# Routing logits, rstd and the router weight's logit reordered between the Pool and Vector engines, with the low-part x split mostly moved to Vector

A Trainium2 kernel in raw Bass, reviewed for correctness before it was run.

## The reference

~~~python
import numpy as np
import jax
import jax.numpy as jnp
def _softmax(x, axis=-1):
    return jax.nn.softmax(x, axis=axis)
def _gelu(x):
    return jax.nn.gelu(x, approximate=True)
def _silu(x):
    return jax.nn.silu(x)
def _sigmoid(x):
    return jax.nn.sigmoid(x)
def _layernorm(x, axis=-1, eps=1e-05):
    m = jnp.mean(x, axis=axis, keepdims=True)
    v = jnp.var(x, axis=axis, keepdims=True)
    return (x - m) / jnp.sqrt(v + eps)
def _scatter_add(tgt, idx, src, axis=0):
    return tgt.at[idx].add(src)
def _segment_sum(src, seg, n):
    return jax.ops.segment_sum(src, seg, n)
kernel_name = 'mk_seq_postln_d1_jaxref_r4_0efc3c'
def setup_inputs(seed: int=0):
    np.random.seed(seed)
    _w = jnp.asarray
    def _L0_attn_setup():
        import jax, jax.numpy as jnp
        import numpy as np
        key = jax.random.key(seed)
        ks = jax.random.split(key, 6)
        B, T, D, N = (8, 1024, 256, 16)
        s = 0.02
        return {'x': jax.random.normal(ks[0], (B, T, D), jnp.float32), 'Wd': jax.random.normal(ks[1], (D, D), jnp.float32) * s, 'bd': jnp.zeros((D,), jnp.float32), 'Wb': jax.random.normal(ks[2], (D, N), jnp.float32) * s, 'bb': jnp.zeros((N,), jnp.float32), 'Wc': jax.random.normal(ks[3], (D, N), jnp.float32) * s, 'bc': jnp.zeros((N,), jnp.float32), 'Wo': jax.random.normal(ks[4], (D, D), jnp.float32) * s, 'bo': jnp.zeros((D,), jnp.float32), 'A': jax.random.normal(ks[5], (D, N), jnp.float32) * 0.01}
    _L0_attn_in = _L0_attn_setup()
    def _L0_ffn_setup():
        import jax, jax.numpy as jnp
        import numpy as np
        B, S, H, I, E = (2, 1024, 256, 128, 8)
        key = jax.random.key(seed)
        ks = jax.random.split(key, 5)
        scale_h = 1.0 / np.sqrt(H)
        scale_i = 1.0 / np.sqrt(I)
        return {'hidden_states': jax.random.normal(ks[0], (B, S, H), dtype=jnp.float32), 'gate_w': jax.random.normal(ks[1], (E, H), dtype=jnp.float32) * scale_h, 'w_gate': jax.random.normal(ks[2], (E, I, H), dtype=jnp.float32) * scale_h, 'w_up': jax.random.normal(ks[3], (E, I, H), dtype=jnp.float32) * scale_h, 'w_down': jax.random.normal(ks[4], (E, H, I), dtype=jnp.float32) * scale_i}
    _L0_ffn_in = _L0_ffn_setup()
    _d = {'L0_attn_x': _L0_attn_in['x'], 'L0_attn_Wd': _L0_attn_in['Wd'], 'L0_attn_bd': _L0_attn_in['bd'], 'L0_attn_Wb': _L0_attn_in['Wb'], 'L0_attn_bb': _L0_attn_in['bb'], 'L0_attn_Wc': _L0_attn_in['Wc'], 'L0_attn_bc': _L0_attn_in['bc'], 'L0_attn_Wo': _L0_attn_in['Wo'], 'L0_attn_bo': _L0_attn_in['bo'], 'L0_attn_A': _L0_attn_in['A'], 'L0_ffn_gate_w': _L0_ffn_in['gate_w'], 'L0_ffn_w_gate': _L0_ffn_in['w_gate'], 'L0_ffn_w_up': _L0_ffn_in['w_up'], 'L0_ffn_w_down': _L0_ffn_in['w_down']}
    _x0 = _d['L0_attn_x']
    _d['L0_attn_x'] = jax.random.normal(jax.random.fold_in(jax.random.key(seed), 1), (4, 1024, 256), dtype=_x0.dtype)
    del _x0
    return _d
def reference(L0_attn_x, L0_attn_Wd, L0_attn_bd, L0_attn_Wb, L0_attn_bb, L0_attn_Wc, L0_attn_bc, L0_attn_Wo, L0_attn_bo, L0_attn_A, L0_ffn_gate_w, L0_ffn_w_gate, L0_ffn_w_up, L0_ffn_w_down):
    def _L0_attn_ref(x, Wd, bd, Wb, bb, Wc, bc, Wo, bo, A):
        import jax, jax.numpy as jnp
        import numpy as np
        delta = jax.nn.softplus(x @ Wd + bd)
        dbar = jnp.mean(delta, axis=-1, keepdims=True)
        Bt = x @ Wb + bb
        Ct = x @ Wc + bc
        sA = jax.nn.sigmoid(jnp.mean(A, axis=0))
        a = 1.0 - dbar
        b = dbar * Bt * sA
        def step(h, ab):
            at, bt = ab
            h = h * at + bt
            return (h, h)
        h0 = jnp.zeros((x.shape[0], A.shape[1]), x.dtype)
        _, hs = jax.lax.scan(step, h0, (jnp.swapaxes(a, 0, 1), jnp.swapaxes(b, 0, 1)))
        hs = jnp.swapaxes(hs, 0, 1)
        y = jnp.sum(hs * Ct, axis=-1, keepdims=True) * x
        return y @ Wo + bo
    def _L0_ffn_ref(hidden_states, gate_w, w_gate, w_up, w_down):
        import jax, jax.numpy as jnp
        import numpy as np
        B, S, H, I, E = (2, 1024, 256, 128, 8)
        b, s, h = hidden_states.shape
        x = hidden_states.reshape(-1, h)
        logits = x @ gate_w.T
        top_v = jnp.max(logits, axis=-1)
        sel = jnp.argmax(logits, axis=-1)
        rw = jax.nn.sigmoid(top_v)
        out = jnp.zeros_like(x)
        n_exp = gate_w.shape[0]
        for e in range(n_exp):
            mask = (sel == e).astype(x.dtype)
            xs = x * (rw * mask)[:, None]
            g = xs @ w_gate[e].T
            u = xs @ w_up[e].T
            out = out + u * jax.nn.silu(g) @ w_down[e].T
        return out.reshape(b, s, h)
    x = L0_attn_x
    x = _layernorm(x + _L0_attn_ref(x, L0_attn_Wd, L0_attn_bd, L0_attn_Wb, L0_attn_bb, L0_attn_Wc, L0_attn_bc, L0_attn_Wo, L0_attn_bo, L0_attn_A), axis=-1)
    x = _layernorm(x + _L0_ffn_ref(x, L0_ffn_gate_w, L0_ffn_w_gate, L0_ffn_w_up, L0_ffn_w_down), axis=-1)
    return x
_drawn_inputs = setup_inputs
def setup_inputs(seed=0):
    import zlib
    import numpy as np
    out = dict(_drawn_inputs(seed))
    spreads = {'L0_attn_bd': (0.0, 0.1),
     'L0_attn_bb': (0.0, 0.1),
     'L0_attn_bc': (0.0, 0.1),
     'L0_attn_bo': (0.0, 0.1)}
    factors = {}
    for name, (base, spread) in spreads.items():
        noise = np.random.default_rng([zlib.crc32(name.encode()), seed]).standard_normal(out[name].shape)
        drawn = base * np.exp(spread * noise) if base else spread * noise
        out[name] = jnp.asarray(drawn.astype(out[name].dtype))
    for name, factor in factors.items():
        out[name] = (out[name] * factor).astype(out[name].dtype)
    return out
~~~

## The kernel before

This version passed the check below.

Parts that the change does not touch are left out, as marked.

~~~python
import concourse.bass as bass
from concourse import mybir
from contextlib import ExitStack
class Step:
    def __init__(self, turn, c, ring):
        self.turn, self.c, self.ring = turn, c, ring
        self.n = turn * ring + c
        self.slot = c % ring
        self.round = turn + c // ring
    def plus(self, d):
        return Step(self.turn, self.c + d, self.ring)
    def within(self, lo, hi):
        return not isinstance(self.n, int) or lo <= self.n < hi
def run_steps(engine, body, first, loop_from, loop_to, last, ring):
    for n in range(first, loop_from):
        body(Step(0, n, ring))
    if loop_to > loop_from:
        with engine.Fori(0, (loop_to - loop_from) // ring) as turn:
            for u in range(ring):
                body(Step(turn, loop_from + u, ring))
    for n in range(loop_to, last):
        body(Step(0, n, ring))
def wait(engine, sem, value):
    if not isinstance(value, int) or value > 0:
        engine.wait_ge(sem, value)
def ssm_attention_then_top1_moe(nc: bass.Bass, x, xt, wdbc, wo, gate_pack, bias_rows, bo, a_tiled, wgu, wdn, out):
    fp32, fp32r, i32 = mybir.dt.float32, mybir.dt.float32r, mybir.dt.int32
    ALU = mybir.AluOpType
    ACT = mybir.ActivationFunctionType
    X_AXIS = mybir.AxisListType.X
    P = 128
    NB, T, D = x.shape
    N = (wdbc.shape[1] - D) // 2
    E = wgu.shape[1]
    F = wdn.shape[1]
    KC = D // P
    CH = T // P
    TILES = CH * NB
    TOK = NB * T
    Q = NB * N
    ZS = D + 2 * N + 2 * E
    G0 = D + 2 * N
    ROW = D + 2
    ST = TILES + E - 1
    EPS = 1e-5
    NO_TOKEN = 1 << 20
    REGION = TILES + 1
    R1, R2 = 2, 8
    R3 = 4
    RES_LAG, STD_LAG, LN_LAG, OUT_LAG = 4, 5, 6, 7
    ctx = ExitStack()
    with ctx:
        def sb(name, shape, dt=fp32):
            return ctx.enter_context(nc.sbuf_tensor(name, shape, dt))
        def sem(name):
            return ctx.enter_context(nc.semaphore(name))
# ... lines 57 to 74 left out
        tile_no, tile_no_i = sb("tile_no", [1, ST]), sb("tile_no_i", [1, ST], i32)
        minus_half = sb("minus_half", [P, NB])
        empty_row = sb("empty_row", [P, ROW])
        w_gu, w_dn = sb("w_gu", [P, E, KC, 2 * F]), sb("w_dn", [P, E, D])
# ... lines 79 to 90 left out
        stats, mv = sb("stats", [P, R1, NB, 6]), sb("mv", [P, R1, NB, 2])
        var_eps = sb("var_eps", [P, R1, NB])
        lg1, lg2, lg3 = (sb(n, [P, R1, NB, E]) for n in ("lg1", "lg2", "lg3"))
        rstd, nmr = sb("rstd", [P, R1, NB]), sb("nmr", [P, R1, NB])
        logits = sb("logits", [P, R1, NB, E])
        rows = sb("rows", [P, R1, NB, ROW])
        top, pick, candidates = sb("top", [P, R1, NB]), sb("pick", [P, R1, NB]), sb("candidates", [P, R1, NB, E])
        picked = sb("picked", [P, R1, 1 + NB, E], fp32r)
        place, dest_f, dest = sb("place", [P, R1, NB, E]), sb("dest_f", [P, R1, NB]), sb("dest", [P, R1, NB], i32)
        rw_t, rw_e, rw_1 = (sb(n, [P, R1, NB]) for n in ("rw_t", "rw_e", "rw_1"))
        ends_i, tiles_i, tiles_f, tiles_in, gap = (sb("ends_i", [P, E], i32), sb("tiles_i", [P, E], i32), sb("tiles_f", [P, E]),
                                                   sb("tiles_in", [P, E]), sb("gap", [P, E]))
# ... lines 103 to 113 left out
        ps = ctx.enter_context(nc.psum_tensor("ps", [P, 8, 512], fp32))
        sorted_rows = nc.dram_tensor("sorted_rows", ((E * REGION + 1) * P, ROW), fp32).ap()
        token_col = D + 1
        RANKS = 64
# ... lines 118 to 120 left out
        consts_ready, empty_ready, empty_stored = sem("consts_ready"), sem("empty_ready"), sem("empty_stored")
        setup_mm, setup_dve, setup_act = sem("setup_mm"), sem("setup_dve"), sem("setup_act")
        xh_ready, xl_ready, xbo_ready = sem("xh_ready"), sem("xl_ready"), sem("xbo_ready")
        z_ready, wo_ready, z_copied = sem("z_ready"), sem("wo_ready"), sem("z_copied")
        abs_ready, exp_ready, soft_ready = sem("abs_ready"), sem("exp_ready"), sem("soft_ready")
        delta_ready, bcd_ready, bcd_copied = sem("delta_ready"), sem("bcd_ready"), sem("bcd_copied")
        keep_ready, drive_ready, h_ready, hc_ready = sem("keep_ready"), sem("drive_ready"), sem("h_ready"), sem("hc_ready")
        s_ready, s_copied, x1p_ready, stats_ready, mv_ready = sem("s_ready"), sem("s_copied"), sem("x1p_ready"), sem("stats_ready"), sem("mv_ready")
        var_ready, rstd_ready, nmr_ready, norm_ready = sem("var_ready"), sem("rstd_ready"), sem("nmr_ready"), sem("norm_ready")
        lg1_ready, lg2_ready, lg3_ready, logits_ready = sem("lg1_ready"), sem("lg2_ready"), sem("lg3_ready"), sem("logits_ready")
        route_step, top_ready, cand_ready, first_ready, pick_ready = sem("route_step"), sem("top_ready"), sem("cand_ready"), sem("first_ready"), sem("pick_ready")
        onehot_ready, earlier_ready, ranks_ready, place_ready, dest_f_ready, dest_ready = sem("onehot_ready"), sem("earlier_ready"), sem("ranks_ready"), sem("place_ready"), sem("dest_f_ready"), sem("dest_ready")
        rw_t_ready, rw_exp_ready, rw_1_ready, rw_ready, token_ready = sem("rw_t_ready"), sem("rw_exp_ready"), sem("rw_1_ready"), sem("rw_ready"), sem("token_ready")
        rows_scattered = [sem(f"rows_scattered{i}") for i in range(R1)]
        ends_ready, ends_i_ready, expert_ready, source_ready, pads_stored = sem("ends_ready"), sem("ends_i_ready"), sem("expert_ready"), sem("source_ready"), sem("pads_stored")
        fr_loaded = [sem(f"fr_loaded{i}") for i in range(R2)]
        fxt_ready, fxt_copied, gu_ready, silu_ready, hid_ready = sem("fxt_ready"), sem("fxt_copied"), sem("gu_ready"), sem("silu_ready"), sem("hid_ready")
        hidt_ready, hidt_copied, y_ready, x2p_ready, fst_ready, fmv_ready = sem("hidt_ready"), sem("hidt_copied"), sem("y_ready"), sem("x2p_ready"), sem("fst_ready"), sem("fmv_ready")
        tok_ready = sem("tok_ready")
        fve_ready, frs_ready, fnm_ready, fout_ready = sem("fve_ready"), sem("frs_ready"), sem("fnm_ready"), sem("fout_ready")
        out_stored = [sem(f"out_stored{i}") for i in range(R2)]
        LOOP1 = (4, 6)
        LOOP2 = (R2 + OUT_LAG, R2 + OUT_LAG + (ST - 1 - R2 - OUT_LAG) // R2 * R2)
        x_v = x.rearrange("b (c p) d -> c p b d", p=P)
        def pad_regions(engine, experts):
            engine.wait_ge(ends_i_ready, 1)
            for e in experts:
                end = nc.s_assert_within(engine.value_load(ends_i[0:1, e:e + 1]), 0, E * REGION * P,
                                         skip_runtime_bounds_check_because="a region's first row plus at most every token")
                engine.dma_start(sorted_rows[bass.ds(end, P), :], empty_row[:, :]).then_inc(pads_stored, 16)
        def on_idle_pool(k):
            return isinstance(k.n, int) and 0 <= k.n < 4
        def on_idle_vector(k):
            return isinstance(k.n, int) and k.n == CH - 1
        block = ctx.enter_context(nc.Block())
        @block.sync
        def _(sp):
            def load_xt(k):
                wait(sp, xh_ready, k.n - 1)
                wait(sp, xl_ready, k.n - 1)
                sp.dma_start(xts[:, k.slot, :, :], xt[bass.ds(k.n, 1), :, :, :].rearrange("c p k t -> p (c k) t"))\
                  .then_inc(xt_loaded[k.slot], 16)
            def load_x(k):
                wait(sp, xbo_ready, (k.n - 1) * 2)
                sp.dma_start(xr[:, k.slot, :, :], x_v[bass.ds(k.n, 1), :, :, :].rearrange("c p b d -> p (c b) d"))\
                  .then_inc(x_loaded[k.slot], 16)
            def load_moe(k):
                some = bass.ds(k.n * (E // CH), E // CH)
                sp.dma_start(w_gu[:, some, :, :], wgu[:, some, :, :]).then_inc(moe_loaded, 16)
                sp.dma_start(w_dn[:, some, :], wdn[some, :, :].rearrange("e f d -> f e d")).then_inc(moe_loaded, 16)
            def load_chunk(k):
                if k.within(0, CH):
                    load_xt(k)
                    load_x(k)
                load_moe(k.plus(-1))
            load_xt(Step(0, 0, R1))
            sp.dma_start(wz[:, :, 0:G0], wdbc.rearrange("(k p) n -> p k n", p=P)).then_inc(wz_loaded, 16)
            sp.dma_start(wo_f[:, :, :], wo.rearrange("(k p) n -> p k n", p=P)).then_inc(wo_loaded, 16)
            load_x(Step(0, 0, R1))
            run_steps(sp, load_chunk, 1, *LOOP1, CH + 1, R1)
            pad_regions(sp, range(0, E // 2))
            sp.wait_ge(source_ready, 1)
            sp.wait_ge(pads_stored, 16 * E)
# ... lines 184 to 186 left out
            def load_tile(j):
                if not j.within(0, ST):
                    return
                at = nc.s_assert_within(sp.value_load(source[0:1, bass.ds(j.n, 1)]), 0, E * REGION,
                                        skip_runtime_bounds_check_because="a sum of counts, cut off at the tile of empty rows")
# ... lines 192 to 199 left out
        def _(act):
# ... lines 201 to 223 left out
            def normalize(k):
                act.wait_ge(nmr_ready, k.n + 1)
                wait(act, rows_scattered[k.slot], 16 * NB * k.round)
                for b in range(NB):
                    act.activation(rows[:, k.slot, b, 0:D], x1p[:, k.slot, b, :], ACT.Identity,
                                   bias=nmr[:, k.slot, b:b + 1], scale=rstd[:, k.slot, b:b + 1]).then_inc(norm_ready, 1)
            def router_exp(k):
                act.wait_ge(rw_t_ready, k.n + 1)
                wait(act, rw_1_ready, k.n - 1)
                act.activation(rw_e[:, k.slot, :], rw_t[:, k.slot, :], ACT.Exp, scale=-1.0).then_inc(rw_exp_ready, 1)
            def step(k):
                f, ff, p1 = k.plus(1), k.plus(2), k.plus(-1)
                if k.within(0, CH):
                    act.wait_ge(bcd_ready, k.n + 1)
# ... lines 238 to 255 left out
            def ffn_step(t):
                nxt, cur, prev, old = t.plus(1), t, t.plus(-2), t.plus(-LN_LAG)
                if nxt.within(0, ST):
                    act.wait_ge(fxt_ready, nxt.n + 1)
# ... lines 260 to 279 left out
        def _(pool):
# ... lines 281 to 290 left out
            pool.iota(rows[:, :, :, token_col:token_col + 1].bitcast(i32),
                      pattern=[[P, R1], [T, NB], [1, 1]], base=-R1 * P, channel_multiplier=1).then_inc(consts_ready, 1)
            pool.memset(minus_half[:, :], -0.5).then_inc(consts_ready, 1)
            pool.wait_ge(consts_ready, 9)
            pool.affine_select(out=ident[:, :], in_=ident[:, :], compare_op=ALU.not_equal, fill=1.0, base=0,
                               pattern=[[-1, P]], channel_multiplier=1).then_inc(consts_ready, 1)
            pool.affine_select(out=below[:, :], in_=below[:, :], compare_op=ALU.is_gt, fill=0.0, base=0,
                               pattern=[[1, P]], channel_multiplier=-1).then_inc(consts_ready, 1)
            pool.affine_select(out=batch_sel[:, :], in_=batch_sel[:, :], compare_op=ALU.is_ge, fill=0.0, base=0,
                               pattern=[[-N, NB]], channel_multiplier=1).then_inc(consts_ready, 1)
            pool.wait_ge(consts_ready, 12)
            pool.affine_select(out=batch_sel[:, :], in_=batch_sel[:, :], compare_op=ALU.is_ge, fill=0.0, base=N - 1,
                               pattern=[[N, NB]], channel_multiplier=-1).then_inc(consts_ready, 1)
            def spread(v):
                return v.rearrange("p (b a) -> p b a", a=1).broadcast_to([P, NB, E])
            def logits_of_products(k):
                if k.within(0, CH):
                    pool.wait_ge(s_copied, k.n + 1)
                    pool.wait_ge(z_copied, (k.n + 1) * 2)
                    wait(pool, lg2_ready, k.n)
                    pool.tensor_tensor(lg1[:, k.slot, :, :], zs[:, k.slot, :, G0 + E:ZS], spread(s_tok[:, k.slot, :]), ALU.mult).then_inc(lg1_ready, 1)
                    pool.wait_ge(lg1_ready, k.n + 1)
                    wait(pool, logits_ready, k.n - 1)
                    pool.tensor_tensor(lg2[:, k.slot, :, :], lg1[:, k.slot, :, :], zs[:, k.slot, :, G0:G0 + E], ALU.add).then_inc(lg2_ready, 1)
            def split_lo(k):
                pool.wait_ge(xh_ready, k.n + 1)
                pool.tensor_tensor(xl[:, k.slot, :, :], xts[:, k.slot, :, :], xh[:, k.slot, :, :].bitcast(fp32), ALU.subtract)\
                    .then_inc(xl_ready, 1)
            split_lo(Step(0, 0, R1))
            def step(k):
                f, ff, p1, p2 = k.plus(1), k.plus(2), k.plus(-1), k.plus(-2)
                vector_adds_bo = on_idle_vector(f)
                if p1.within(0, CH):
                    pool.wait_ge(var_ready, p1.n + 1)
                    wait(pool, norm_ready, (p1.n - 1) * NB)
                    wait(pool, rw_t_ready, p1.n - 1)
                    wait(pool, cand_ready, p1.n - 1)
                    pool.tensor_tensor(rstd[:, p1.slot, :], var_eps[:, p1.slot, :], minus_half[:, :], ALU.pow)\
                        .then_inc(rstd_ready, 1)
                    pool.tensor_tensor(lg3[:, p1.slot, :, :], gate_sum[:, :].rearrange("p (a e) -> p a e", a=1).broadcast_to([P, NB, E]),
                                       spread(mv[:, p1.slot, :, 0]), ALU.mult).then_inc(lg3_ready, 1)
                    pool.wait_ge(lg3_ready, p1.n + 1)
                    pool.wait_ge(lg2_ready, p1.n + 1)
                    pool.tensor_tensor(logits[:, p1.slot, :, :], lg2[:, p1.slot, :, :], lg3[:, p1.slot, :, :], ALU.subtract)\
                        .then_inc(logits_ready, 1)
                def add_bo(lo, hi):
                    pool.tensor_tensor(xbo[:, f.slot, lo:hi, :], xr[:, f.slot, lo:hi, :],
                                       bo_row[:, :].rearrange("p (a d) -> p a d", a=1).broadcast_to([P, hi - lo, D]), ALU.add)\
                        .then_inc(xbo_ready, 1)
                if on_idle_pool(ff):
                    split_lo(ff)
                if f.within(0, CH) and not vector_adds_bo:
                    pool.wait_ge(x_loaded[f.slot], 16 * (f.round + 1))
                    if isinstance(f.n, int) and f.n == 0:
                        pool.wait_ge(bo_loaded, 16)
                    wait(pool, x1p_ready, (f.n - 1) * NB)
                    add_bo(0, NB // 2)
                if f.within(0, CH):
                    logits_of_products(k)
                if p2.within(0, CH):
                    pool.wait_ge(norm_ready, (p2.n + 1) * NB)
                    pool.wait_ge(rw_ready, p2.n + 1)
                    wait(pool, token_ready, p2.n + 1)
                    pool.wait_ge(dest_ready, p2.n + 1)
                if f.within(0, CH) and not vector_adds_bo:
                    add_bo(NB // 2, NB)
                if p2.within(0, CH):
                    for b in range(NB):
                        pool.indirect_dma_start(sorted_rows[:, :], bass.IndirectOffsetOnAxis(dest[:, p2.slot, b:b + 1], axis=0),
                                                rows[:, p2.slot, b, :], None).then_inc(rows_scattered[p2.slot], 16)
                if not f.within(0, CH):
                    logits_of_products(k)
            run_steps(pool, step, -1, *LOOP1, CH + 2, R1)
            def ffn_step(t):
                std, old = t.plus(-STD_LAG), t.plus(-OUT_LAG)
                if old.within(0, ST):
                    pool.wait_ge(fout_ready, old.n + 1)
                    pool.wait_ge(tok_ready, old.n + 1)
                if std.within(0, ST):
                    r = std.c % R3
                    pool.wait_ge(fve_ready, std.n + 1)
                    wait(pool, fout_ready, std.n + 1 - R3)
                    pool.tensor_tensor(frs[:, r:r + 1], fve[:, r:r + 1], minus_half[:, 0:1], ALU.pow).then_inc(frs_ready, 1)
                if old.within(0, ST):
                    pool.indirect_dma_start(out[:, :], bass.IndirectOffsetOnAxis(token[:, old.slot:old.slot + 1], axis=0),
# ... lines 376 to 379 left out
        def _(dve):
# ... lines 381 to 412 left out
            for kc in range(KC):
                ins = dve.tensor_scalar(bogw[:, kc, :], gwt_f[:, kc, :], bo_col[:, kc:kc + 1], None, ALU.mult)
                ins.then_inc(setup_dve, 1)
            def split_bias(lo, hi):
# ... lines 417 to 439 left out
                dve.wait_ge(z_copied, k.n * 2 + p + 1)
                dve.tensor_scalar(az[:, k.slot, 2 * p:2 * p + 2, :].bitcast(i32), pair.bitcast(i32), 0x7FFFFFFF, None, ALU.bitwise_and)\
                   .then_inc(abs_ready, 1)
            def scan_inputs(k):
                b_t, d_t = bcd[:, k.slot, 0, :], bcd[:, k.slot, 2, :]
                dve.wait_ge(bcd_copied, k.n + 1)
                dve.tensor_scalar(keep_h[:, k.slot, :], d_t, -1.0 / D, 1.0, ALU.mult, ALU.add).then_inc(keep_ready, 1)
                dve.scalar_tensor_tensor(drive[:, k.slot, :], d_t, 1.0 / D, b_t, ALU.mult, ALU.mult).then_inc(drive_ready, 1)
            def scan(k):
                dve.wait_ge(keep_ready, k.n + 1)
                dve.wait_ge(drive_ready, k.n + 1)
                dve.tensor_tensor_scan(hs[:, k.slot, :], keep_h[:, k.slot, :], drive[:, k.slot, :],
                                       hs[:, 1 - k.slot, P - 1:P], ALU.mult, ALU.add).then_inc(h_ready, 1)
            def scan_times_c(k):
                c_t = bcd[:, k.slot, 1, :]
                dve.wait_ge(h_ready, k.n + 1)
                wait(dve, s_ready, k.n - 1)
                dve.tensor_tensor(hc[:, k.slot, :], hs[:, k.slot, :], c_t, ALU.mult).then_inc(hc_ready, 1)
            def copy_s(k):
                dve.wait_ge(s_ready, k.n + 1)
                dve.tensor_copy(s_tok[:, k.slot, :], ps[:, 7, 0:NB]).then_inc(s_copied, 1)
            def residual_stats(k):
                dve.wait_ge(s_copied, k.n + 1)
                dve.wait_ge(xbo_ready, (k.n + 1) * 2)
                wait(dve, norm_ready, (k.n - 1) * NB)
                wait(dve, logits_ready, k.n - 1)
                routing = route(k.plus(-1)) if k.plus(-1).within(0, CH) else [lambda: None] * NB
                for b in range(NB):
                    dve.wait_ge(wo_ready, k.n * NB + b // 2 * 2 + 2)
                    dve.scalar_tensor_tensor(x1p[:, k.slot, b, :], ps[:, 2 + 2 * k.slot + b // 2, b % 2 * D:(b % 2 + 1) * D],
                                             s_tok[:, k.slot, b:b + 1], xbo[:, k.slot, b, :], ALU.mult, ALU.add).then_inc(x1p_ready, 1)
                    routing[b]()
                for b in range(NB):
                    dve.wait_ge(x1p_ready, k.n * NB + b + 1)
                    dve.bn_stats(stats[:, k.slot, b, :], x1p[:, k.slot, b, :]).then_inc(stats_ready, 1)
            def mean_var(k):
                for b in range(NB):
                    dve.bn_aggr(mv[:, k.slot, b, :], stats[:, k.slot, b, :]).then_inc(mv_ready, 1)
            def variance_eps(k):
                dve.wait_ge(mv_ready, (k.n + 1) * NB)
                dve.tensor_scalar(var_eps[:, k.slot, :], mv[:, k.slot, :, 1], EPS, None, ALU.add).then_inc(var_ready, 1)
            def neg_mean_rstd(k):
                dve.wait_ge(rstd_ready, k.n + 1)
                dve.scalar_tensor_tensor(nmr[:, k.slot, :], mv[:, k.slot, :, 0], -1.0, rstd[:, k.slot, :], ALU.mult, ALU.mult)\
                   .then_inc(nmr_ready, 1)
            falls = falling[:, :].rearrange("p (a e) -> p a e", a=1).broadcast_to([P, NB, E])
            def per_expert(v):
                return v.rearrange("p (b a) -> p b a", a=1).broadcast_to([P, NB, E])
            def route_top(k):
                dve.wait_ge(logits_ready, k.n + 1)
                dve.reduce_max(top[:, k.slot, :], logits[:, k.slot, :, :], X_AXIS).then_inc(top_ready, 1)
            def route_cand(k):
                dve.wait_ge(top_ready, k.n + 1)
                dve.tensor_tensor(rw_t[:, k.slot, :], top[:, k.slot, :], rstd[:, k.slot, :], ALU.mult).then_inc(rw_t_ready, 1)
                dve.tensor_tensor(candidates[:, k.slot, :, :], logits[:, k.slot, :, :], per_expert(top[:, k.slot, :]), ALU.is_ge)\
                   .then_inc(cand_ready, 1)
            def route_first(k):
                dve.wait_ge(cand_ready, k.n + 1)
                dve.tensor_tensor(candidates[:, k.slot, :, :], candidates[:, k.slot, :, :], falls, ALU.mult).then_inc(first_ready, 1)
            def route_pick(k):
                dve.wait_ge(first_ready, k.n + 1)
                dve.reduce_max(pick[:, k.slot, :], candidates[:, k.slot, :, :], X_AXIS).then_inc(pick_ready, 1)
            def route_onehot(k):
                dve.wait_ge(pick_ready, k.n + 1)
                wait(dve, ranks_ready, k.n - 1)
                wait(dve, place_ready, k.n - 1)
                dve.tensor_tensor(picked[:, k.slot, 1:1 + NB, :], falls, per_expert(pick[:, k.slot, :]), ALU.is_equal).then_inc(onehot_ready, 1)
            def route(k):
                return [lambda: route_cand(k), lambda: route_first(k), lambda: route_pick(k), lambda: route_onehot(k)]
            def route_earlier(k):
                dve.wait_ge(onehot_ready, k.n + 1)
                wait(dve, ranks_ready, k.n)
                with nc.allow_low_precision(reason="whole numbers below 2048 are exact in float32r"):
                    dve.reduce_sum(picked[:, 1 - k.slot, 0, :], picked[:, k.slot, :, :].bitcast(fp32).rearrange("p b e -> p e b"), X_AXIS)\
                       .then_inc(earlier_ready, 1)
            def router_weight_1(k):
                dve.wait_ge(rw_exp_ready, k.n + 1)
                dve.tensor_scalar_add(rw_1[:, k.slot, :], rw_e[:, k.slot, :], 1.0).then_inc(rw_1_ready, 1)
            def router_weight(k):
                dve.wait_ge(rw_1_ready, k.n + 1)
                wait(dve, rows_scattered[k.slot], 16 * NB * k.round)
                dve.reciprocal(rows[:, k.slot, :, D], rw_1[:, k.slot, :]).then_inc(rw_ready, 1)
                numbers = rows[:, k.slot, :, token_col].bitcast(i32)
                dve.tensor_scalar(numbers, numbers, R1 * P, None, ALU.add).then_inc(token_ready, 1)
            def places(k):
                dve.wait_ge(ranks_ready, k.n + 1)
                wait(dve, dest_f_ready, k.n)
                dve.tensor_tensor(place[:, k.slot, :, :], ps[:, 7, RANKS:RANKS + NB * E].rearrange("p (b e) -> p b e", e=E),
                                  picked[:, k.slot, 1:1 + NB, :].bitcast(fp32), ALU.mult).then_inc(place_ready, 1)
            def destinations(k):
                dve.wait_ge(place_ready, k.n + 1)
                dve.reduce_sum(dest_f[:, k.slot, :], place[:, k.slot, :, :], X_AXIS).then_inc(dest_f_ready, 1)
            def integer_destinations(k):
                dve.wait_ge(dest_f_ready, k.n + 1)
                wait(dve, rows_scattered[k.slot], 16 * NB * k.round)
                dve.tensor_copy(dest[:, k.slot, :], dest_f[:, k.slot, :]).then_inc(dest_ready, 1)
            def split_here(k):
                return k.within(1, CH)
            def add_bo(k):
                dve.wait_ge(x_loaded[k.slot], 16 * (k.round + 1))
                dve.wait_ge(x1p_ready, (k.n - 1) * NB)
                dve.tensor_tensor(xbo[:, k.slot, :, :], xr[:, k.slot, :, :],
                                  bo_row[:, :].rearrange("p (a d) -> p a d", a=1).broadcast_to([P, NB, D]), ALU.add).then_inc(xbo_ready, 2)
            def step(k):
                f, ff, p1, p2 = k.plus(1), k.plus(2), k.plus(-1), k.plus(-2)
                front, back = f.within(0, CH), k.within(0, CH)
                if split_here(ff):
                    split_hi(ff)
                if p2.within(0, CH):
                    places(p2)
                if split_here(ff) and not on_idle_pool(ff):
                    split_lo(ff)
                if on_idle_vector(f):
                    add_bo(f)
                if p2.within(0, CH):
                    destinations(p2)
                if back:
                    scan_inputs(k)
                draining = isinstance(k.n, int) and k.n >= CH - 2
                if p1.within(0, CH) and not draining:
                    neg_mean_rstd(p1)
                if back:
                    scan(k)
                if p2.within(0, CH):
                    integer_destinations(p2)
                if back:
                    scan_times_c(k)
                if p1.within(0, CH) and draining:
                    neg_mean_rstd(p1)
                if front:
                    abs_z(f, 1)
                if back:
                    copy_s(k)
                if front:
                    wait(dve, bcd_ready, f.n - 1)
                    dve.tensor_copy(bcd_tok[:, f.slot, 0:2, :].rearrange("p c (b n) -> p c b n", n=N),
                                    zs[:, f.slot, :, D:G0].rearrange("p b (c n) -> p c b n", n=N)).then_inc(delta_ready, 1)
                if p1.within(0, CH):
                    route_top(p1)
                if back:
                    residual_stats(k)
                elif p1.within(0, CH):
                    for part in route(p1):
                        part()
                if front:
                    dve.wait_ge(soft_ready, (f.n + 1) * 2)
                    dve.tensor_tensor(bcd_tok[:, f.slot, 2, :].rearrange("p (b n) -> p b n", n=N),
                                      relu_sum[:, f.slot, :].rearrange("p (b a) -> p b a", a=1).broadcast_to([P, NB, N]),
                                      ln_sum[:, f.slot, :].rearrange("p (b a) -> p b a", a=1).broadcast_to([P, NB, N]),
                                      ALU.add).then_inc(delta_ready, 1)
                if p1.within(0, CH):
                    route_earlier(p1)
                if isinstance(k.n, int) and k.n == CH:
                    dve.wait_ge(ends_ready, 1)
                    dve.tensor_copy(ends_i[:, :], ps[:, 0, 0:E]).then_inc(ends_i_ready, 1)
                if p1.within(0, CH):
                    router_weight_1(p1)
                if back and ff.within(0, CH):
                    dve.wait_ge(stats_ready, (k.n + 1) * NB)
                if ff.within(0, CH):
                    abs_z(ff, 0)
                if back:
                    if not ff.within(0, CH):
                        dve.wait_ge(stats_ready, (k.n + 1) * NB)
                    mean_var(k)
                if p1.within(0, CH):
                    router_weight(p1)
                if back:
                    variance_eps(k)
            step(Step(0, -2, R1))
            dve.wait_ge(setup_act, 1)
            link(dve.tensor_scalar_add(sig_a[:, 1:2], sig_a[:, 0:1], 1.0))
            link(dve.reciprocal(sig_a[:, 0:1], sig_a[:, 1:2]))
            dve.tensor_scalar(batch_sel[:, :], batch_sel[:, :], sig_a[:, 0:1], None, ALU.mult).then_inc(setup_dve, 1)
            run_steps(dve, step, -1, *LOOP1, CH + 2, R1)
            link(dve.tensor_scalar(tiles_i[:, :], ps[:, 0, 0:E], float(P - 1), None, ALU.add))
            link(dve.tensor_scalar(tiles_i[:, :], tiles_i[:, :], P.bit_length() - 1, None, ALU.logical_shift_right))
            link(dve.tensor_copy(tiles_f[:, :], tiles_i[:, :]))
            link(dve.tensor_tensor(tiles_f[:, :], tiles_f[:, :], region[:, :], ALU.subtract))
            link(dve.tensor_tensor_scan(tiles_in[:, :], ones[:, 0:E], tiles_f[:, :], 0.0, ALU.mult, ALU.add))
            link(dve.tensor_scalar(gap[:, :], tiles_f[:, :], -1.0, float(REGION), ALU.mult, ALU.add))
            per_tile = "p (a e) -> p a e"
            link(dve.tensor_tensor(past[:, :, :], tile_no[:, :].rearrange("p (t a) -> p t a", a=1).broadcast_to([1, ST, E]),
                                   tiles_in[0:1, :].rearrange(per_tile, a=1).broadcast_to([1, ST, E]), ALU.is_ge))
            link(dve.tensor_tensor(past_gap[:, :, :], past[:, :, :], gap[0:1, :].rearrange(per_tile, a=1).broadcast_to([1, ST, E]), ALU.mult))
            link(dve.reduce_sum(source_f[:, :], past_gap[:, :, :], X_AXIS))
            link(dve.tensor_tensor(source_f[:, :], source_f[:, :], tile_no[:, :], ALU.add))
# ... lines 627 to 629 left out
            def ffn_step(t):
                cur, res, old = t, t.plus(-RES_LAG), t.plus(-LN_LAG)
                if res.within(0, ST):
                    r = res.c % R3
# ... lines 634 to 640 left out
                if old.within(0, ST):
                    r = old.c % R3
                    dve.wait_ge(frs_ready, old.n + 1)
                    wait(dve, fout_ready, old.n + 1 - R3)
                    dve.scalar_tensor_tensor(fnm[:, r:r + 1], fmv[:, r, 0:1], -1.0, frs[:, r:r + 1], ALU.mult, ALU.mult)\
                       .then_inc(fnm_ready, 1)
                if res.within(0, ST):
                    dve.wait_ge(fst_ready, res.n + 1)
                if cur.within(0, ST):
                    dve.wait_ge(silu_ready, cur.n + 1)
                    wait(dve, hidt_ready, cur.n - 1)
                    dve.scalar_tensor_tensor(hid[:, cur.c % 2, :], ps[:, cur.c % 2, F:2 * F], fr[:, cur.slot, D:D + 1],
                                             silu_g[:, cur.c % 2, :], ALU.mult, ALU.mult).then_inc(hid_ready, 1)
                if res.within(0, ST):
                    r = res.c % R3
# ... lines 656 to 660 left out
        def _(pe):
# ... lines 662 to 678 left out
            def products(dst, k, b, w_hi, w_lo, bias):
                tok = slice(b * P, (b + 1) * P)
                terms = [(xh, w_hi), (xh, w_lo), (xl, w_hi)]
                for i, (xs, w) in enumerate(terms):
                    for kc in range(KC):
                        mm = pe.matmul(dst, xs[:, k.slot, kc, tok], w[:, kc, :], start=(i == 0 and kc == 0),
                                       stop=(not bias and i == len(terms) - 1 and kc == KC - 1))
                if bias:
                    if isinstance(k.n, int) and k.n == 0 and b == 0:
                        pe.wait_ge(setup_dve, 12)
                    mm = pe.matmul(dst, two_ones[:, :], bias_hl[:, :], start=False, stop=True)
                return mm
            def tile_pair(k, p):
                if p == 0:
                    pe.wait_ge(xh_ready, k.n + 1)
                    pe.wait_ge(xl_ready, k.n + 1)
                for b in (2 * p, 2 * p + 1):
                    wait(pe, z_copied, k.n * 2 + p)
                    products(ps[:, b % 2, 0:ZS], k, b, wz_hi, wz_lo, True).then_inc(z_ready, 1)
                if isinstance(k.n, int) and k.n == 0 and p == 0:
                    pe.wait_ge(setup_dve, 13)
                wait(pe, x1p_ready, (k.n - 2) * NB + 2 * p + 2)
# ... lines 701 to 712 left out
            def step(k):
                f, ff, p1 = k.plus(1), k.plus(2), k.plus(-1)
                front, back = f.within(0, CH), k.within(0, CH)
                if back:
                    pe.wait_ge(delta_ready, (k.n + 1) * 2)
                    wait(pe, bcd_copied, k.n)
# ... lines 719 to 722 left out
                if front:
                    tile_pair(f, 1)
                if back:
                    pe.wait_ge(hc_ready, k.n + 1)
                    wait(pe, s_copied, k.n)
# ... lines 728 to 731 left out
                if p1.within(0, CH):
                    wait(pe, s_copied, k.n + 1 if back else CH)
                    ranks(p1)
            step(Step(0, -2, R1))
# ... lines 736 to 749 left out
            def load_expert(j):
                stretch = (isinstance(j.n, int), j.c)
                if stretch not in experts:
                    experts[stretch] = nc.s_assert_within(pe.value_load(expert[0:1, bass.ds(j.n, 1)]), 0, E - 1,
                                                          skip_runtime_bounds_check_because="a count of experts, cut off at E - 1")
                return experts[stretch]
            def ffn_step(t):
                cur, nxt, prev, old = t, t.plus(1), t.plus(-2), t.plus(-3)
                if old.within(0, ST):
                    e_old = load_expert(old)
# ... lines 760 to 788 left out
def kernel(**inputs):
# ... lines 790 to 810 left out
    for name, a in given.items():
        a = _np.ascontiguousarray(a)
        arrays[f"in_{name}"] = a
        args[name] = nc.dram_tensor(f"in_{name}", a.shape, _mybir.dt.from_np(a.dtype), kind="ExternalInput").ap()
    args["out"] = nc.dram_tensor("out", (nb * t, d), _mybir.dt.float32, kind="ExternalOutput").ap()
    ssm_attention_then_top1_moe(nc, **args)
    r = _run(nc, [arrays], core_ids=[0])
    return r.results[0]["out"].reshape(nb, t, d)
~~~

## The change

The change shortens the path from layer-norm statistics to routing. Pool computes the router logits as soon as the means exist (`mv_ready`), and takes the inverse standard deviation by `ALU.pow` afterwards. On Vector, the product of top logit and rstd becomes its own step, `route_logit`, so choosing the expert no longer includes it. The last chunk gets its own order in `route_last`, and Pool keeps only the first chunk's `split_lo`, Vector doing the others.

~~~diff
--- before.py
+++ after.py
@@ -148,9 +148,9 @@
                 end = nc.s_assert_within(engine.value_load(ends_i[0:1, e:e + 1]), 0, E * REGION * P,
                                          skip_runtime_bounds_check_because="a region's first row plus at most every token")
                 engine.dma_start(sorted_rows[bass.ds(end, P), :], empty_row[:, :]).then_inc(pads_stored, 16)
         def on_idle_pool(k):
-            return isinstance(k.n, int) and 0 <= k.n < 4
+            return isinstance(k.n, int) and k.n == 0
         def on_idle_vector(k):
             return isinstance(k.n, int) and k.n == CH - 1
         block = ctx.enter_context(nc.Block())
         @block.sync
@@ -320,20 +320,20 @@
             def step(k):
                 f, ff, p1, p2 = k.plus(1), k.plus(2), k.plus(-1), k.plus(-2)
                 vector_adds_bo = on_idle_vector(f)
                 if p1.within(0, CH):
-                    pool.wait_ge(var_ready, p1.n + 1)
-                    wait(pool, norm_ready, (p1.n - 1) * NB)
-                    wait(pool, rw_t_ready, p1.n - 1)
+                    pool.wait_ge(mv_ready, (p1.n + 1) * NB)
                     wait(pool, cand_ready, p1.n - 1)
-                    pool.tensor_tensor(rstd[:, p1.slot, :], var_eps[:, p1.slot, :], minus_half[:, :], ALU.pow)\
-                        .then_inc(rstd_ready, 1)
                     pool.tensor_tensor(lg3[:, p1.slot, :, :], gate_sum[:, :].rearrange("p (a e) -> p a e", a=1).broadcast_to([P, NB, E]),
                                        spread(mv[:, p1.slot, :, 0]), ALU.mult).then_inc(lg3_ready, 1)
                     pool.wait_ge(lg3_ready, p1.n + 1)
                     pool.wait_ge(lg2_ready, p1.n + 1)
                     pool.tensor_tensor(logits[:, p1.slot, :, :], lg2[:, p1.slot, :, :], lg3[:, p1.slot, :, :], ALU.subtract)\
                         .then_inc(logits_ready, 1)
+                    pool.wait_ge(var_ready, p1.n + 1)
+                    wait(pool, norm_ready, (p1.n - 1) * NB)
+                    wait(pool, rw_t_ready, p1.n - 1)
+                    pool.tensor_tensor(rstd[:, p1.slot, :], var_eps[:, p1.slot, :], minus_half[:, :], ALU.pow).then_inc(rstd_ready, 1)
                 def add_bo(lo, hi):
                     pool.tensor_tensor(xbo[:, f.slot, lo:hi, :], xr[:, f.slot, lo:hi, :],
                                        bo_row[:, :].rearrange("p (a d) -> p a d", a=1).broadcast_to([P, hi - lo, D]), ALU.add)\
                         .then_inc(xbo_ready, 1)
@@ -467,8 +467,10 @@
                 for b in range(NB):
                     dve.wait_ge(wo_ready, k.n * NB + b // 2 * 2 + 2)
                     dve.scalar_tensor_tensor(x1p[:, k.slot, b, :], ps[:, 2 + 2 * k.slot + b // 2, b % 2 * D:(b % 2 + 1) * D],
                                              s_tok[:, k.slot, b:b + 1], xbo[:, k.slot, b, :], ALU.mult, ALU.add).then_inc(x1p_ready, 1)
+                    if b == 0 and k.plus(-1).within(0, CH):
+                        route_logit(k.plus(-1))
                     routing[b]()
                 for b in range(NB):
                     dve.wait_ge(x1p_ready, k.n * NB + b + 1)
                     dve.bn_stats(stats[:, k.slot, b, :], x1p[:, k.slot, b, :]).then_inc(stats_ready, 1)
@@ -487,11 +489,13 @@
                 return v.rearrange("p (b a) -> p b a", a=1).broadcast_to([P, NB, E])
             def route_top(k):
                 dve.wait_ge(logits_ready, k.n + 1)
                 dve.reduce_max(top[:, k.slot, :], logits[:, k.slot, :, :], X_AXIS).then_inc(top_ready, 1)
+            def route_logit(k):
+                dve.wait_ge(rstd_ready, k.n + 1)
+                dve.tensor_tensor(rw_t[:, k.slot, :], top[:, k.slot, :], rstd[:, k.slot, :], ALU.mult).then_inc(rw_t_ready, 1)
             def route_cand(k):
                 dve.wait_ge(top_ready, k.n + 1)
-                dve.tensor_tensor(rw_t[:, k.slot, :], top[:, k.slot, :], rstd[:, k.slot, :], ALU.mult).then_inc(rw_t_ready, 1)
                 dve.tensor_tensor(candidates[:, k.slot, :, :], logits[:, k.slot, :, :], per_expert(top[:, k.slot, :]), ALU.is_ge)\
                    .then_inc(cand_ready, 1)
             def route_first(k):
                 dve.wait_ge(cand_ready, k.n + 1)
@@ -505,8 +509,11 @@
                 wait(dve, place_ready, k.n - 1)
                 dve.tensor_tensor(picked[:, k.slot, 1:1 + NB, :], falls, per_expert(pick[:, k.slot, :]), ALU.is_equal).then_inc(onehot_ready, 1)
             def route(k):
                 return [lambda: route_cand(k), lambda: route_first(k), lambda: route_pick(k), lambda: route_onehot(k)]
+            def route_last(k):
+                for part in (route_cand, route_first, route_pick, neg_mean_rstd, route_logit, route_onehot):
+                    part(k)
             def route_earlier(k):
                 dve.wait_ge(onehot_ready, k.n + 1)
                 wait(dve, ranks_ready, k.n)
                 with nc.allow_low_precision(reason="whole numbers below 2048 are exact in float32r"):
@@ -563,9 +570,9 @@
                 if p2.within(0, CH):
                     integer_destinations(p2)
                 if back:
                     scan_times_c(k)
-                if p1.within(0, CH) and draining:
+                if p1.within(0, CH) and draining and back:
                     neg_mean_rstd(p1)
                 if front:
                     abs_z(f, 1)
                 if back:
@@ -578,10 +585,9 @@
                     route_top(p1)
                 if back:
                     residual_stats(k)
                 elif p1.within(0, CH):
-                    for part in route(p1):
-                        part()
+                    route_last(p1)
                 if front:
                     dve.wait_ge(soft_ready, (f.n + 1) * 2)
                     dve.tensor_tensor(bcd_tok[:, f.slot, 2, :].rearrange("p (b n) -> p b n", n=N),
                                       relu_sum[:, f.slot, :].rearrange("p (b a) -> p b a", a=1).broadcast_to([P, NB, N]),
~~~

## The check

The check is the build for the chip, then a run in the instruction-level simulator with its race detector on. The run must end, and the outputs must be finite and agree with the reference within bounds. The ways it can end:

A. it passes
B. a data race: two accesses to the same memory (SBUF, PSUM or DRAM) that nothing orders, a PSUM bank conflict among them
C. a semaphore race: a wait that different increments can meet, or an increment or clear that is not ordered with a wait and can change what the wait sees
D. deadlock or hang: instructions wait on each other for ever, whether the build finds the cycle, the simulator stops, or the run times out
E. NaN or inf turns up in an output or on the way
F. wrong values: finite, but they differ from the reference by more than the check allows
G. a read of memory that was never written or still holds another tile's data, or an access out of bounds
H. the build refuses the kernel: no space, an operand or instruction that the hardware rules do not allow, or a check of the builder such as low-precision accumulation
I. the chip stops the program with an error

## The review, before the run

Sizes: NB = 4, CH = 8, R1 = 2, LOOP1 = (4, 6). Vector's steps run from -2 to 9, with 4 and 5 inside the hardware loop. Bodies in the omitted lines are assumed to behave as they did before.

**`split_lo` hand-over.** Pool's `step` starts at k = -1, where ff = 1, so `k.n == 0` never holds there and Pool splits only chunk 0, through the explicit call. Vector now splits chunks 1 to 7, each once. `xl_ready` thus has two incrementing engines. Vector's step -2 runs `abs_z(ff, 0)` for chunk 0, which waits for `z_copied` >= 1. That copy follows PE's chunk-0 product, which waited for `xl_ready` >= 1. Pool's increment therefore precedes Vector's first one. Safe.

**`mv` and `lg3`.** `pool.wait_ge(mv_ready, (p1.n + 1) * NB)` matches four `bn_aggr` increments per chunk. `mv` is overwritten two chunks later, after `residual_stats` waited for `logits_ready`. Safe.

**`logits` reuse.** Pool still waits for `cand_ready` before writing, and the candidates follow `route_top`. Safe.

**`rstd` and `var_eps` reuse.** The `norm_ready` and `rw_t_ready` waits still stand before the pow. `neg_mean_rstd` waits for `rstd_ready` before `var_eps` is written again. Safe.

**`top` and `rw_t` reuse.** Logits no longer follow the `rw_t_ready` wait. However, `router_weight_1` waits for `rw_exp_ready`, and ACT's exp waited for `rw_t_ready`. The old reads therefore end before the slot is rewritten. Safe.

**Counts and deadlock.** `neg_mean_rstd` runs once per chunk: early for steps 1 to 5, after `scan_times_c` for 6 and 7, and in `route_last` for 8. `route_logit` runs once per chunk. Pool's step k needs nothing from Vector's step k before its rstd. No cycle found.

**Read of `top` in `route_logit`.** This place deserves the least trust. The old `route_cand` began with `dve.wait_ge(top_ready, k.n + 1)` and only then formed `rw_t` from `top`. The multiply has moved to `route_logit`, whose only wait is `dve.wait_ge(rstd_ready, k.n + 1)`.

Inside `residual_stats` it is called at b = 0, before `routing[b]()`. So it runs before `route_cand` makes the `top_ready` wait.

Take step k = 1, with p1 = 0. Vector issues `route_top(0)`, a `reduce_max` that writes `top[:, 0, :]` and raises `top_ready` to 1. It next waits for `s_copied` >= 2, `xbo_ready` >= 4 and `wo_ready` >= 6, and issues the x1p operation for b = 0. It waits for `rstd_ready` >= 1 and then reads `top[:, 0, :]`.

None of those waits implies that the reduction finished:
- `s_copied` comes from `copy_s`, issued before `route_top`.
- `xbo_ready` and `wo_ready` come from work that does not depend on this reduction.
- `rstd_ready` comes from Pool's pow, which follows logits and `var_ready` and never `top_ready`.

The same holds at steps 1 to 7, loop trip included. `route_last` is sound, because there `route_cand` has already waited for `top_ready`.

Writer and reader are both on Vector, but program order is not enough. The Trainium skill's VectorE page says the pipeline drain does not make a same-engine read-after-write safe. It also reports that one intervening Vector op cleared the stale read on the chip, and there is one here. The kernel does not rely on distance, though: `bn_stats` waits for `x1p_ready` after several operations, `residual_stats` waits for `s_copied` after two, and Pool waits for its own `lg2_ready` a step later. A detector that orders by semaphores has nothing between this write and this read.

**Numerics and shapes.** The formulas, shapes and dtypes are unchanged. If the simulator's values follow program order, they would be right.

Chances: A 15%, B 77%, C 2%, D 2%, E 0.5%, F 2%, G 0.5%, H 0.5%, I 0.5%.

Forecast: B

## The result

The version failed with a data race.

~~~text
RaceCondition: Single-core race (core 0)
READ(top) without proper synchronization with prior op WRITE(top) which is DVE instruction #75, but this READ is only synchronized with DVE instructions through #73.
Prior Instruction I-1927 : DVE TensorReduce wait:S[logits_ready]>=1 out=[dt.float32@top_set:[[8, 128], [1, 4]]] in=[dt.float32@logits_set:[[64, 128], [8, 4], [1, 8]]] op=AluOpType.max axis=AxisListType.X  update:S[top_ready]++1
Current Instruction I-1933 : DVE TensorTensor wait:S[rstd_ready]>=1 out=[dt.float32@rw_t_set:[[8, 128], [1, 4]]] in=[dt.float32@top_set:[[8, 128], [1, 4]], dt.float32@rstd_set:[[8, 128], [1, 4]]] op=AluOpType.mult  update:S[rw_t_ready]++1
~~~

## The repair

A later version passed the same check. Against the failing version:

~~~diff
--- before.py
+++ after.py
@@ -486,18 +486,19 @@
                    .then_inc(nmr_ready, 1)
             falls = falling[:, :].rearrange("p (a e) -> p a e", a=1).broadcast_to([P, NB, E])
             def per_expert(v):
                 return v.rearrange("p (b a) -> p b a", a=1).broadcast_to([P, NB, E])
             def route_top(k):
                 dve.wait_ge(logits_ready, k.n + 1)
                 dve.reduce_max(top[:, k.slot, :], logits[:, k.slot, :, :], X_AXIS).then_inc(top_ready, 1)
             def route_logit(k):
                 dve.wait_ge(rstd_ready, k.n + 1)
+                dve.wait_ge(top_ready, k.n + 1)
                 dve.tensor_tensor(rw_t[:, k.slot, :], top[:, k.slot, :], rstd[:, k.slot, :], ALU.mult).then_inc(rw_t_ready, 1)
             def route_cand(k):
                 dve.wait_ge(top_ready, k.n + 1)
                 dve.tensor_tensor(candidates[:, k.slot, :, :], logits[:, k.slot, :, :], per_expert(top[:, k.slot, :]), ALU.is_ge)\
                    .then_inc(cand_ready, 1)
             def route_first(k):
                 dve.wait_ge(cand_ready, k.n + 1)
                 dve.tensor_tensor(candidates[:, k.slot, :, :], candidates[:, k.slot, :, :], falls, ALU.mult).then_inc(first_ready, 1)
             def route_pick(k):
~~~

## Why

The fault is in `route_logit`. The change took the multiply that forms `rw_t` out of `route_cand`, where `dve.wait_ge(top_ready, k.n + 1)` stood directly before it. The new function waits only with `dve.wait_ge(rstd_ready, k.n + 1)`, yet it reads both `top` and `rstd`.

Its call site removes the cover that another wait could have given. In `residual_stats` the call under `if b == 0 and k.plus(-1).within(0, CH):` comes before `routing[b]()`. At b = 0 that entry is `route_cand`, which holds the `top_ready` wait, so the read is issued first and the wait follows it.

The message can be placed. The current instruction waits for `rstd_ready` >= 1, so its chunk is 0 and the step is k = 1. The Vector engine's order from `copy_s` on in that step is:

1. `copy_s(1)`, which raises `s_copied` to 2.
2. The `bcd_tok` copy of chunk 2, which raises `delta_ready`.
3. `route_top(0)`, the `TensorReduce` that writes `top` and raises `top_ready` to 1.
4. The x1p operation for b = 0, after waits on `s_copied`, `xbo_ready` and `wo_ready`.
5. The `TensorTensor` of `route_logit(0)`, after `rstd_ready` >= 1.

The write is DVE instruction #75 and the read is ordered only through #73. If the tool numbers these operations consecutively, #74 is the `bcd_tok` copy and #73 is `copy_s(1)`. That fits `dve.wait_ge(s_copied, k.n + 1)` in `residual_stats`, a wait that `copy_s(1)` meets. The numbering is inferred.

The `rstd_ready` wait gives no edge to the reduction. Pool raises it after the pow, which follows `mv_ready`, `lg3_ready`, `lg2_ready` and `var_ready`, and Pool's `step` has no wait for `top_ready`. Both `route_top` and the pow follow the logits, but neither orders the other.

The repair adds one line to `route_logit`: `dve.wait_ge(top_ready, k.n + 1)`. It makes the multiply wait for the completion of the reduction for the same chunk, so it cures the missing order and does not merely quiet the detector. It cannot deadlock, because `route_top` is issued earlier in the same step on the same engine. In `route_last` the line is redundant, since `route_cand` has already waited there. The later version passed with this as the only line changed.

The other hunks have nothing to do with the fault: the narrower `on_idle_pool`, Pool's new order of logits and rstd, `draining and back`, and `route_last`. They all stand unchanged in the passing version.

The run shows only the first offending pair. By the code the same gap exists at steps 2 to 7, loop trips included, but the failing run does not show those. Calling `route_logit` after `routing[b]()` at b = 0 would also put the wait first (not run).

## On a chip

Harm is possible but not shown: the Trainium skill's VectorE page reports stale same-engine read-after-write when nothing waits, including a reduction's `[P, 1]` result read by the next operation as its scalar operand. The same page reports that one intervening Vector operation removed the effect, and the x1p operation stands in between here, so the chip may well give right values by distance alone. No chip run of this kernel is shown.

## The review in hindsight

The review was right, and it named both the pair and the missing edge. The deciding step was to compare the moved multiply with its old place, where the `top_ready` wait stood before it, and to ask whether any wait now in force implies that the reduction finished: none does. It then checked the call order in `residual_stats` and saw that the read comes "before `route_cand` makes the `top_ready` wait".

Working the k = 1 case with numbers also paid off. It listed `s_copied` >= 2 as a wait in force and noted that `copy_s` is issued before `route_top`, which agrees with the tool's "only synchronized with DVE instructions through #73".

It did not let the shared engine or the one intervening operation close the matter. It compared the place with the kernel's own habit of semaphore waits between distant Vector operations. The claim that steps 2 to 7 share the gap follows from the code, though the run stopped at the first.

## What to carry to other kernels

When an operation is moved out of a function, list every operand it reads and find the wait that now covers each one. The wait it used to rely on may have stayed behind, or may now come after it. Two operations on one Vector queue still need a wait or an explicit drain between a write and its read: the race detector did not accept queue order here, and the VectorE page says the pipeline drain is not such an order.
